# A change to a kernel

A Trainium2 kernel in Tile. Each change is traced through the code before it is run; then its result is given, and at the end why.

## The inputs

The reference program's inputs, by name, type and shape:

~~~text
L0_attn_x: float32 [2, 1024, 128]
L0_attn_wq: float32 [1024, 128]
L0_attn_w_kv_down: float32 [64, 128]
L0_attn_w_k_up: float32 [1024, 64]
L0_attn_w_v_up: float32 [1024, 64]
L0_attn_wo: float32 [128, 1024]
L0_ffn_Wg: float32 [128, 6]
L0_ffn_bg: float32 [6]
L0_ffn_W1: float32 [6, 128, 256]
L0_ffn_b1: float32 [6, 256]
L0_ffn_W2: float32 [6, 256, 128]
L0_ffn_b2: float32 [6, 128]
L1_attn_w_qc: float32 [128, 32]
L1_attn_w_qup: float32 [32, 512]
L1_attn_w_k: float32 [128, 64]
L1_attn_w_v: float32 [128, 64]
L1_attn_g_qnorm: float32 [64]
L1_attn_g_knorm: float32 [64]
L1_attn_w_gate: float32 [64, 3]
L1_attn_b_gate: float32 [3]
L1_attn_sink_logit: float32 [8]
L1_attn_w_out_group: float32 [2, 256, 64]
L1_attn_w_out: float32 [128, 128]
L1_ffn_m1: float32 [128, 64]
L1_ffn_m2: float32 [64, 8, 64]
L1_ffn_mb: float32 [8, 64]
L1_ffn_w1: float32 [128, 8, 64]
L1_ffn_w2: float32 [64, 8, 128]
L1_ffn_b2: float32 [128]
L2_attn_norm_w: float32 [128]
L2_attn_Wq: float32 [128, 1024]
L2_attn_Wkv: float32 [128, 2048]
L2_attn_Wo: float32 [1024, 128]
L2_attn_q_gamma: float32 [16, 64]
L2_attn_k_gamma: float32 [16, 64]
L2_ffn_router_w: float32 [128, 8]
L2_ffn_w1: float32 [8, 128, 512]
L2_ffn_b1: float32 [8, 512]
L2_ffn_w2: float32 [8, 512, 128]
L2_ffn_b2: float32 [8, 128]
L2_ffn_gamma: float32 [8, 128]
L2_ffn_beta: float32 [8, 128]
L3_attn_Wz: float32 [128, 128]
L3_attn_bz: float32 [128]
L3_attn_Wh: float32 [128, 128]
L3_attn_bh: float32 [128]
L3_attn_swish_beta: float32 []
L3_attn_ln_gamma: float32 [128]
L3_attn_ln_beta: float32 [128]
L3_ffn_ln1_weight: float32 [128]
L3_ffn_ln1_bias: float32 [128]
L3_ffn_ln2_weight: float32 [128]
L3_ffn_ln2_bias: float32 [128]
L3_ffn_qkv_weight: float32 [192, 128]
L3_ffn_proj_weight: float32 [128, 128]
L3_ffn_router_weight: float32 [8, 128]
L3_ffn_moe_w1: float32 [8, 128, 256]
L3_ffn_moe_w2: float32 [8, 256, 128]
~~~

## The kernel

This version passes the check below. Parts that the changes do not touch are left out, as marked.

~~~python
from collections import deque
from contextlib import ExitStack
from functools import partial
import numpy as np
import concourse.bass as bass
import concourse.tile as tile
from concourse import mybir
from concourse._compat import with_exitstack
F32 = mybir.dt.float32
I32 = mybir.dt.int32
BF16 = mybir.dt.bfloat16
AF = mybir.ActivationFunctionType
ALU = mybir.AluOpType
AX = mybir.AxisListType
PSUM = bass.MemoryType.PSUM
P = 128
NT = 16
TB = 8
NC = 4
S = 1024
NEG = -1.0e30
BIG = 3.0e38
HALVES = (slice(0, 64), slice(64, 128))
class Ctx:
    PAUSE = 3.0
    def __init__(self, tc, dram):
        self.tc, self.nc, self.dram = tc, tc.nc, dram
        self.threads = []
        self.now = 0.0
    def load(self, pool, name, eng=None, rows=None):
        src = self.dram[name]
# ... lines 32 to 38 left out
    def pool(self, name, bufs=1, side=None):
        return self.tc.tile_pool(name=name, bufs=bufs, side=side, reuse_waits="tile")
    def pair(self, name):
        return self.psum.tile([P, 2, 512], F32, tag="pair", name=name, bufs=2)
    def long(self, name):
        return self.psum.tile([P, 512], F32, tag="long", name=name, bufs=2)
    def bank(self, name):
        return self.psum.tile([P, 512], F32, tag="bank", name=name, bufs=2)
    def later(self, key, pieces):
        self.threads.append([key, deque(pieces), self.now])
    def tick(self, us, width=2):
        self.now += us
        for thread in self.threads[:width]:
            self.advance(thread)
# ... lines 53 to 62 left out
    def waits(self, key):
        return any(t[0] == key for t in self.threads)
    def need(self, key):
        for thread in [t for t in self.threads if t[0] == key]:
            self.advance(thread, True)
# ... lines 68 to 72 left out
def inv_sqrt(c, out, in_, scale, eps):
    v = c.nc.vector
    shape = list(in_.shape)
    flat = int(np.prod(shape[1:]))
    t = c.act.tile(shape, F32, tag=f"nw{flat}", name="nw", bufs=2)
    h = c.act.tile(shape, F32, tag=f"nh{flat}", name="nh", bufs=2)
    v.tensor_scalar(h, in_, scale, eps, ALU.mult, ALU.add)
    v.tensor_scalar(out.bitcast(I32), h.bitcast(I32), -0.5, float(0x5F3759DF), ALU.mult, ALU.add)
    for _ in range(3):
        v.tensor_mul(t, out, out)
        v.scalar_tensor_tensor(t, h, -0.5, t, ALU.mult, ALU.mult)
        v.scalar_tensor_tensor(out, t, 1.5, out, ALU.add, ALU.mult)
# ... lines 85 to 94 left out
def norm_stats(c, r, xs, *scales):
# ... lines 96 to 103 left out
    for k, (scale, eps) in enumerate(scales):
        rs = c.act.tile([P, 4], F32, tag=f"ln_rs{k}", name="ln_rs", bufs=4)
        off = c.act.tile([P, 4], F32, tag=f"ln_off{k}", name="ln_off", bufs=4)
        inv_sqrt(c, rs, var, scale / P, eps)
# ... lines 108 to 117 left out
def by_feature(c, k, src, scale=None, bias=None):
    nc = c.nc
    pt = c.bank("pt")
    for j in range(4):
        nc.tensor.transpose(pt[:, j * P : (j + 1) * P], src[:, j, :], c.ident)
    xT = c.act.tile([P, 512], F32, tag="xT", name="xT", bufs=5)
    if scale is None:
        evac(nc, k, xT, pt)
    elif bias is None:
        nc.scalar.mul(xT, pt, scale)
    else:
        nc.scalar.activation(xT, pt, AF.Identity, scale=scale, bias=bias)
    return xT
def norm_pieces(c, r, q, scale=1.0, eps=1e-5, weight=None, by=2):
# ... lines 132 to 136 left out
    def turn():
        r["xT"] = by_feature(c, q if by == 2 else 0, r["xn"], weight)
    return [partial(norm_stats, c, r, xs, (scale, eps)), 4.5, apply, 4.0, turn, 2.0]
def top2(c, v, n, rows=(None, None)):
    nc = c.nc
    rev = c.rev8[:, 8 - n : 8].unsqueeze(1).to_broadcast([P, 4, n])
    def largest(x, k):
# ... lines 144 to 146 left out
        nc.vector.tensor_reduce(m, x, AX.X, ALU.max)
        nc.vector.tensor_tensor(eq, x, m.unsqueeze(2).to_broadcast([P, 4, n]), ALU.is_equal)
        nc.vector.tensor_tensor(eq, eq, rev, ALU.mult)
        nc.vector.tensor_reduce(f, eq, AX.X, ALU.max)
        row = eq if rows[k - 1] is None else rows[k - 1]
        nc.vector.tensor_tensor(row, eq, f.unsqueeze(2).to_broadcast([P, 4, n]), ALU.is_equal)
# ... lines 153 to 158 left out
def router_logits(c, r, w, n, bias=None):
    nc = c.nc
    pl = c.bank("pl")[:, 0 : 4 * n].rearrange("p (t n) -> p t n", t=4)
    for t in range(4):
        nc.tensor.matmul(pl[:, t, :], lhsT=r["xT"][:, t * P : (t + 1) * P], rhs=w, start=True, stop=True)
# ... lines 164 to 166 left out
    else:
        nc.vector.tensor_tensor(lg, pl, bias.unsqueeze(1).to_broadcast([P, 4, n]), ALU.add)
    return lg
def pair_gates(c, lg, n, rows=(None, None), values=(None, None)):
# ... lines 171 to 175 left out
    def end():
# ... lines 177 to 180 left out
        nc.vector.tensor_tensor(g, o1, v1.unsqueeze(2).to_broadcast([P, 4, n]), ALU.mult)
        nc.vector.tensor_tensor(h, o2, v2.unsqueeze(2).to_broadcast([P, 4, n]), ALU.mult)
# ... lines 183 to 185 left out
def gate_pieces(c, r, q, router, n, rows, bias=None, places=lambda: ()):
    nc = c.nc
    def gates():
        r["end"] = pair_gates(c, router_logits(c, r, router, n, bias), n, *places())
    def gates_end():
        r["g"] = r.pop("end")()
    def turn():
# ... lines 193 to 199 stand in the diff
        for j in range(4):
            nc.tensor.matmul(pb[:, j, :], lhsT=r["gT"][:, j * P : (j + 1) * P], rhs=rows, start=True, stop=True)
        xs = c.x[:, 4 * q : 4 * q + 4, :]
        nc.vector.tensor_add(xs, xs, pb)
    return [gates, 5.0, gates_end, 4.0, turn, 2.0, add, 0.1]
def experts(c, pool, rs, w1, w2, b1, func, n, hc, combine, key, us, width=2):
    nc = c.nc
    def hidden(q, e):
        hT = pool.tile([P, hc, 512], F32, tag="hT", name="hT", bufs=2)
        for k in range(0, hc, 2):
            ph = c.pair("ph")
            for a in range(2):
                nc.tensor.matmul(
                    ph[:, a, :], lhsT=w1[:, e, (k + a) * P : (k + a + 1) * P], rhs=rs[q]["xT"], start=True, stop=True
# ... lines 214 to 222 left out
        py = c.long("py").rearrange("p (j d) -> p j d", j=4)
# ... lines 224 to 234 left out
    for q in range(NC):
        c.need((key, q))
        for e in range(n):
# ... lines 238 to 241 left out
            c.tick(us, width)
    output(*last)
    c.tick(us, width)
def add_gated(c, rs, tile_of, n, done):
    def combine(q, e, py):
# ... lines 247 to 249 left out
        if e == n - 1:
            done(q)
# ... lines 252 to 267 left out
def l0_weights(c, pool):
    names = "Wg W1 b1 W2 b2".split()
    w = {n: c.load(pool, f"l0f_{n}") for n in names}
    w["bg"] = c.load(pool, "l0f_bg", rows=P)
    for n in "wq wo".split():
# ... lines 273 to 276 left out
    for r, k in ((slice(0, 64), "wku"), (slice(64, 128), "wkur")):
        c.nc.sync.dma_start(out=w["wkd"][:, r], in_=c.dram["l0a_wkd"])
        c.nc.sync.dma_start(out=w["wk"][r, :], in_=c.dram[f"l0a_{k}"])
        c.nc.sync.dma_start(out=w["wv"][r, :], in_=c.dram["l0a_wvu"])
    w["cs"] = pool.tile([P, 2, S], F32, tag="cs", name="cs")
    for k, n in enumerate(("cos", "sin")):
        c.nc.sync.dma_start(out=w["cs"][:, k, :], in_=c.dram[f"l0a_{n}"])
# ... lines 284 to 286 left out
def l0_ffn(c, w, rs, key, done):
    with c.pool("l0f") as pool:
        experts(
            c, pool, rs, w["W1"], w["W2"], w["b1"], AF.Gelu, 6, 2, add_gated(c, rs, in_order, 6, done), key, 4.0
        )
BLOCKS = ((0, 0), (1, 0), (1, 1))
def l0_attn(c, w, rs, key, done):
    nc = c.nc
    with c.pool("l0a", 2) as pool:
        bank, two_banks = c.bank, c.pair
        def latent(b):
# ... lines 298 to 300 left out
            for q in range(2):
                c.need((key, 2 * b + q))
                nc.tensor.matmul(pl[:, q, :], lhsT=w["wkd"], rhs=rs[2 * b + q]["xT"], start=True, stop=True)
            flat = pl.rearrange("p q s -> p (q s)")
            nc.scalar.mul(latk, flat, 0.125)
            nc.vector.tensor_copy(lat, flat)
            return lat, latk
        def values(lat, d):
            v = pool.tile([P, TB, 256], F32, tag="v", name="v")
            def piece(j):
                pv = two_banks("pv")
                for a, r in enumerate(HALVES):
                    nc.tensor.matmul(
                        pv[:, a, 0:256],
# ... lines 315 to 319 left out
                evac(nc, j // 2, v[:, j : j + 2, :], pv[:, :, 0:256])
            return v, [partial(piece, j) for j in range(0, TB, 2)]
        def project(b, latk, p):
# ... lines 323 to 330 left out
            def queries():
                pr = two_banks("pr")
                for q in range(2):
                    nc.tensor.matmul(pr[:, q, :], lhsT=w["wq"][:, cols], rhs=rs[2 * b + q]["xT"], start=True, stop=True)
# ... lines 335 to 347 left out
            return qk, [queries, partial(keys, 0), partial(turned, 0), partial(turned, 1), partial(keys, 1)]
        def scores(u, n, i):
# ... lines 350 to 367 left out
            if diag:
                own = ps[:, :, W - P : W]
                nc.vector.tensor_tensor(own, own, c.causal.unsqueeze(1).to_broadcast([P, 2, P]), ALU.add)
            nm = u["nm"][:, n, i, :]
            nc.vector.tensor_reduce(nm, ps[:, :, :W], AX.X, ALU.max, negate=True)
# ... lines 373 to 380 left out
        def turn(u, n, j):
            lo = j if BLOCKS[n][0] == BLOCKS[n][1] else 0
            pTs = []
            for h in range(2):
                pt = bank("ptp")
# ... lines 386 to 406 left out
        def ratios(u, n):
# ... lines 408 to 410 left out
            else:
# ... lines 412 to 416 left out
                nc.vector.tensor_tensor(f, t.unsqueeze(1).to_broadcast([P, 2, 8]), nm, ALU.subtract)
# ... lines 418 to 421 left out
                nc.vector.tensor_tensor(ri, f, t.unsqueeze(1).to_broadcast([P, 2, 8]), ALU.mult)
            for m in (0,) if n == 0 else (1, 2):
                u["wide", m] = pool.tile([P, 4, 2, 64], F32, tag="wide", name="wide")
                nc.gpsimd.tensor_copy(u["wide", m], u["ri"][:, m].unsqueeze(3).to_broadcast([P, 4, 2, 64]))
        def divide(u, n):
            pr = bank("pr")
# ... lines 428 to 442 left out
        def output(b, us):
            def piece(i):
                py = bank("py")[:, 0:256].rearrange("p (j d) -> p j d", j=2)
# ... lines 446 to 454 left out
                xs = c.x[:, b * TB + i : b * TB + i + 2, :]
                nc.vector.tensor_add(xs, xs, py)
                if us[3]["p"] == 7 and i % 4 == 2:
                    done(2 * b + i // 4)
            return [partial(piece, i) for i in range(0, TB, 2)]
        units = [dict(b=b, p=p) for b in range(2) for p in range(8)]
        steps = [(u, n, i) for u in units for n in range(3) for i in range(4)]
# ... lines 462 to 474 left out
        def begin(k):
            pieces, vp = start(units[k + 1])
# ... lines 477 to 480 left out
        pieces, vp = start(units[0])
        for piece in pieces + vp:
            piece()
        for k in range(len(units)):
            if k + 1 < len(units):
                later[12 * k + 2].append(partial(begin, k))
            for n in range(3):
                later[12 * k + 4 * n + 9].append(partial(divide, units[k], n))
            for n, step in ((0, 7), (1, 12)):
                later[12 * k + step].append(partial(ratios, units[k], n))
        for s in range(len(later)):
# ... lines 492 to 499 left out
            c.tick(3.4)
            if s % 48 == 47 + 5 - 48 and s > 48:
                k = (s - 5) // 12
                for d, piece in zip((2, 3, 6, 8), output(units[k]["b"], units[k - 3 : k + 1])):
                    later[s + d].append(piece)
def l1_weights(c, pool):
    w = {n: c.load(pool, f"l1f_{n}", c.nc.scalar) for n in "m1 m2mb w1 w2".split()}
    w["b2"] = pool.tile([3, P], BF16, tag="l1f_b2", name="l1f_b2")
    with c.pool("parts1") as work:
        three_parts(c, work, c.load(work, "l1f_b2", c.nc.scalar, rows=3), w["b2"])
    for n in "qc qup kv gq gk gate out".split():
        w[n] = c.load(pool, f"l1a_{n}", c.nc.scalar)
    w["og"] = pool.tile([P, 4, 64], F32, tag="l1a_og", name="l1a_og")
    for g, r in enumerate(HALVES):
        for a, s in enumerate(HALVES):
# ... lines 515 to 522 stand in the diff
def l1_ffn(c, w, rs, key, done, ticks=1):
    nc = c.nc
    with c.pool("l1f", 2) as pool:
        def latent(q):
            c.need((key, q))
            lr = pool.tile([65, 512], F32, tag="lr", name="lr")
            nc.gpsimd.memset(lr[64:65, :], 1.0)
            pl = c.bank("pl")[0:64, :]
            nc.tensor.matmul(pl, lhsT=w["m1"], rhs=rs[q]["xT"], start=True, stop=True)
            nc.scalar.copy(lr[0:64, :], pl)
            rs[q]["lr"] = lr
        def choose(t):
# ... lines 535 to 537 left out
            nc.tensor.matmul(pr[:, 1, :], lhsT=rs[t // 4]["xT"][:, s_], rhs=w["w1"], start=True, stop=True)
# ... lines 539 to 541 left out
            nc.vector.tensor_reduce(mx, pm, AX.X, ALU.max)
            nc.vector.tensor_tensor(eq, pm, mx.unsqueeze(2).to_broadcast([P, 8, 64]), ALU.is_equal)
            nc.gpsimd.tensor_mul(eq, eq, w["rev"].unsqueeze(1).to_broadcast([P, 8, 64]))
# ... lines 545 to 547 left out
        def first(eq, av):
            fi = pool.tile([P, 8], F32, tag="fi", name="fi")
            nc.vector.tensor_reduce(fi, eq, AX.X, ALU.max)
            nc.gpsimd.tensor_sub(eq, eq, fi.unsqueeze(2).to_broadcast([P, 8, 64]))
        def chosen(eq, av):
            nc.vector.scalar_tensor_tensor(av, eq.rearrange("p j y -> p (j y)"), 0.0, av, ALU.is_equal, ALU.mult)
        def output(t, av):
            pt = c.bank("pt")
# ... lines 556 to 560 left out
        def add(t, aT):
# ... lines 562 to 566 left out
            if t % 4 == 3:
                done(t // 4)
        latent(0)
        av, aT = {}, {}
        for t in range(NT + 5):
            if 0 <= t - 1 < NT:
                first(*av[t - 1])
# ... lines 574 to 579 left out
            if ticks > 1:
                c.tick(5.0 / ticks)
            if 0 <= t - 4 < NT:
                aT[t - 4] = output(t - 4, av.pop(t - 4)[1])
            if ticks > 2:
                c.tick(5.0 / ticks)
            if 0 <= t - 5 < NT:
                add(t - 5, aT.pop(t - 5))
            c.tick(5.0 / ticks)
def l1_keep(c, keep, w):
# ... lines 590 to 599 left out
    for b in range(2):
        s = {"b": b}
        for n, shape in dict(qT=[4, S], kT=[S], v=[TB, 64], vx=[TB, 64], kc=[64], gt=[TB, 8, 3]).items():
            s[n] = keep.tile([P] + shape, F32, tag=f"{n}{b}", name=n)
        nc.gpsimd.memset(s["kc"], 0.0)
        nc.gpsimd.memset(s["vx"], 0.0)
        k["seqs"].append(s)
    return k
def l1_attn_prep(c, w, rs, work, k, q):
    nc = c.nc
    r, s = rs[q], k["seqs"][q // 2]
    qT, kT, v, vx, kc, gt = (s[n] for n in "qT kT v vx kc gt".split())
    j0 = q % 2 * 4
# ... lines 613 to 620 stand in the diff
    def heads(j):
        hd = r["hd"][:, j, 0:9, :]
        s_ = slice(j * P, (j + 1) * P)
        pq = c.pair("pq")
        nc.tensor.matmul(pq[:, 0, :], lhsT=r["qcT"][:, s_], rhs=w["qup"], start=True, stop=True)
# ... lines 626 to 637 stand in the diff
            nc.vector.tensor_tensor(mc[:, :, a, :], ro[:, :, a, :], cs, ALU.mult)
            nc.gpsimd.tensor_tensor(ms[:, :, a, :], ro[:, :, a, :], sn, ALU.mult)
# ... lines 640 to 650 stand in the diff
        hd, s_ = r["hd"][:, j], slice((j0 + j) * P, (j0 + j + 1) * P)
        pt = c.pair("pt")
        for p in range(5):
            nc.tensor.transpose(
                pt[:, p // 4, (p % 4) * P : (p % 4 + 1) * P],
                hd[:, 2 * p : 2 * p + 2, :].rearrange("p h d -> p (h d)"),
                c.ident,
# ... lines 658 to 660 left out
    def gates():
        pg = c.bank("pg")[:, 0:96].rearrange("p (j g) -> p j g", j=4)
# ... lines 663 to 672 left out
        nc.vector.tensor_tensor(
            gf,
            pg.rearrange("p j (h g) -> p (j h) g", g=3),
            w["bgate"].unsqueeze(1).to_broadcast([P, 32, 3]),
# ... lines 677 to 682 left out
        nc.vector.tensor_reduce(gs, gf, AX.X, ALU.add)
        nc.vector.tensor_scalar(gs, gs, 1e-6, None, ALU.max)
        nc.vector.reciprocal(gs, gs)
        nc.vector.tensor_tensor(gf, gf, gs.unsqueeze(2).to_broadcast([P, 32, 3]), ALU.mult)
        for a, rows in enumerate(HALVES):
            km = kc[rows, 32 * a + 4 * j0 : 32 * a + 4 * j0 + 16]
            part = kT[rows, j0 * P : (j0 + 4) * P].rearrange("p (n s) -> p n s", s=32)
            nc.vector.tensor_reduce(km, part, AX.X, ALU.add)
# ... lines 691 to 707 stand in the diff
        two_banks = c.pair
        def small(name):
            return c.long(name)[:, 0:256]
        def negated_scores(out, in_, bias, first, least):
            nc.vector.tensor_tensor_reduce(out, in_, bias, -1.0, first, ALU.add, ALU.min, least)
        def blocks(u):
# ... lines 714 to 723 left out
            u["sw"] = work.tile([P, 8, 256], F32, tag="sw", name="sw")
            nc.gpsimd.memset(u["sw"][:, :, 32 : (64 if i else 128)], 0.0)
            sc = work.tile([P, 8, 33], F32, tag="sc", name="sc")
            nc.gpsimd.tensor_copy(sc[:, :, 32:33], w["sink"].unsqueeze(2))
            nc.vector.tensor_tensor(
                sc[:, :, 0:32], pc, w["compm"][:, i, :].unsqueeze(1).to_broadcast([P, 8, 32]), ALU.add
            )
            mx = work.tile([P, 8], F32, tag="cmx", name="cmx")
            nc.vector.tensor_reduce(mx, sc, AX.X, ALU.max)
            ec = work.tile([P, 8, 33], F32, tag="ec", name="ec", bufs=1)
            nc.vector.tensor_tensor(ec, sc, mx.unsqueeze(2).to_broadcast([P, 8, 33]), ALU.subtract)
            nc.scalar.activation(ec, ec, AF.Exp)
            cd = work.tile([P, 8], F32, tag="cd", name="cd")
            nc.vector.tensor_reduce(cd, ec, AX.X, ALU.add)
            nc.vector.reciprocal(cd, cd)
            nc.vector.tensor_mul(cd, cd, u["gt"][:, i, :, 0])
            if i == 0:
                nc.vector.tensor_scalar(cd, cd, w["anyb"], None, ALU.mult)
            nc.vector.tensor_tensor(
                u["sw"][:, :, 0:32], ec[:, :, 0:32], cd.unsqueeze(2).to_broadcast([P, 8, 32]), ALU.mult
            )
            u["sc"] = sc
        def choice(u, hs):
            if u["i"] < 4:
                return
# ... lines 749 to 755 stand in the diff
                nc.vector.max(m8, sc[:, h, 0:32])
                nc.vector.match_replace(wk[:, h, :], m8, sc[:, h, 0:32], -BIG)
                n8 = work.tile([P, 8], F32, tag="n8", name="n8", bufs=4)
                nc.vector.max(n8, wk[:, h, :])
# ... lines 760 to 767 stand in the diff
            bw = (i + 1) * P - lo
            if g == 0:
                u["nw"] = work.tile([P, 8], F32, tag="nw", name="nw")
                u["rw"] = work.tile([P, 8], F32, tag="rw", name="rw")
                u["es"] = work.tile([P, 8], F32, tag="es", name="es")
            ps = two_banks("psw")
# ... lines 774 to 783 left out
            for k in range(2):
                for a in range(2):
                    h = 4 * g + 2 * k + a
                    out = u["sw"][:, h, 256 - bw :]
                    negated_scores(
                        out, ps[:, a, 256 * k : 256 * k + bw], w["band"][:, 192 - bw :], nsink[:, h : h + 1], u["nw"][:, h : h + 1]
# ... lines 790 to 800 left out
            nc.gpsimd.tensor_tensor(sw, sw, rw.unsqueeze(2).to_broadcast([P, 4, bw]), ALU.mult)
        def scores(u, p, a):
# ... lines 803 to 818 left out
            for k in range(2):
                h = 2 * p + k
                out, in_ = u["pe"][:, h, 512 * a : 512 * a + n], ps[:, k, :n]
                first = u["nm"][:, h, 0:1] if a else BIG
                least = u["nm"][:, h, a : a + 1]
                if i < 4:
                    negated_scores(out, in_, cm[:, 512 - n :], first, least)
                else:
                    blk = lambda x: x.rearrange("p (n s) -> p n s", s=32)
                    bias = u["sb"][:, h, 16 * a : 16 * a + n // 32].unsqueeze(2).to_broadcast([P, n // 32, 32])
                    negated_scores(blk(out), blk(in_), bias, first, least)
# ... lines 830 to 844 left out
            nc.gpsimd.tensor_add(own, own, u["sw"][:, hs, P : 2 * P])
        turned = [0]
        def turn(u, j):
            x = u["sw"][:, :, 0:P] if j > u["i"] else u["pe"][:, :, j * P : (j + 1) * P]
            pTs = []
            for g in range(2):
                pt = c.bank("pt")
# ... lines 852 to 858 left out
        def mix(u, j, first, last):
            if first:
                u["po"] = c.long("po")
            for g, r in enumerate(HALVES):
                lhsT = u["vx"][:, u["i"], :] if j > u["i"] else u["v"][:, j, :]
                nc.tensor.matmul(u["po"][r, :], lhsT=lhsT, rhs=u["pT"][j][g], start=first, stop=last)
# ... lines 865 to 876 left out
        def output(u):
            py = small("py")[:, 0:P]
            nc.tensor.matmul(py, lhsT=u["yT"], rhs=w["out"], start=True, stop=True)
            xs = c.x[:, u["b"] * TB + u["i"], :]
            nc.vector.tensor_add(xs, xs, py)
            if u["i"] % 4 == 3:
                done(2 * u["b"] + u["i"] // 4)
        units = [dict(s, i=i) for s in seqs for i in range(TB)]
# ... lines 885 to 888 left out
        def queue(u):
            js = [u["i"] + 1] + list(range(u["i"] + 1))
            for k, j in enumerate(js):
                def step(k=k, j=j):
                    turn(u, j)
                    if k:
                        mix(u, js[k - 1], k == 1, False)
                pending.append(step)
# ... lines 897 to 902 stand in the diff
            window(u, 1)
            slots = [(p, a) for p in range(4) for a in range(1 + (u["i"] >= 4))]
            left = len(pending)
            for k, (p, a) in enumerate(slots):
# ... lines 907 to 912 stand in the diff
                        hs = [h for h in range(8) if (k - 1) * step <= h < k * step]
                        if hs:
                            choice(units[n + 1], hs)
                while len(pending) > left - (k + 1) * left // len(slots):
                    mix_step()
                c.tick(4.4)
            queue(u)
        while pending:
            mix_step()
TILES = 23
GROUPS = [range(i, min(i + 4, TILES)) for i in range(0, TILES, 4)]
def l2_consts(c, pool):
    w = {n: c.load(pool, f"l2f_{n}") for n in "router beta".split()}
    nc = c.nc
    shapes = dict(iota=[P], lower=[8, 8], pidx=[1], tcol=[2, 8])
    w |= {n: pool.tile([P] + shape, F32, tag=n, name=n) for n, shape in shapes.items()}
    w["before"] = pool.tile([P, P], BF16, tag="before", name="before")
    nc.vector.tensor_scalar(w["before"], c.causal, -1.0, None, ALU.is_lt)
    pi = c.bank("pi")
    nc.tensor.matmul(pi[:, 0:P], lhsT=c.ones16, rhs=w["before"], start=True, stop=True)
    nc.tensor.matmul(pi[:, P : P + 1], lhsT=w["before"], rhs=c.ones16[:, 0:1], start=True, stop=True)
# ... lines 934 to 938 left out
    nc.vector.tensor_tensor(
        w["lower"],
        eight.unsqueeze(2).to_broadcast([P, 8, 8]),
        eight.unsqueeze(1).to_broadcast([P, 8, 8]),
        ALU.is_gt,
    )
    return w
def l2_attn_weights(c, pool):
    w = {n: c.load(pool, f"l2a_{n}") for n in "wq wkv wo norm gq gk".split()}
# ... lines 948 to 951 left out
def l2_sets(c, dpool):
    t = dpool.tile([P, 8, 772], F32, tag="sets", name="sets")
    for cols, src in (
        (slice(0, 512), c.dram["l2f_w1"]),
        (slice(512, 516), c.dram["l2f_b1"].rearrange("p (e k) -> p e k", k=4)),
        (slice(516, 644), c.dram["l2f_b2"].rearrange("o (e d) -> o e d", d=P).to_broadcast([P, 8, P])),
        (slice(644, 772), c.dram["l2f_gamma"].rearrange("o (e d) -> o e d", d=P).to_broadcast([P, 8, P])),
# ... lines 959 to 961 left out
def l2_half(c, dpool, name, qs):
    h = {"name": name, "qs": qs, "ready": 0, "then": []}
# ... lines 964 to 966 left out
def l2_ffn_prep(c, w, keep, h, a):
    nc = c.nc
    q, r = h["qs"][a], {}
    tiles = slice(4 * a, 4 * a + 4)
    norm = norm_pieces(c, r, q, by=8)
    def begin():
        if "o" not in h:
            h["o"] = keep.tile([P, 2, TB, 8], F32, tag="ho", name="ho", bufs=2)
            h["g"] = keep.tile([P, 2, TB], F32, tag="hg", name="hg", bufs=2)
    def store():
        nc.sync.dma_start(out=h["xd"][512 * a : 512 * a + 512, :].rearrange("(j p) d -> p j d", p=P), in_=r["xn"])
    def chosen():
        h["ready"] += 1
        if h["ready"] == 2:
# ... lines 981 to 986 left out
def l2_route(c, w, keep, h):
# ... lines 988 to 991 left out
    def wide(a, n):
        return a.unsqueeze(1).to_broadcast([P, n, a.shape[1]])
    def long(a, n):
        return a.unsqueeze(2).to_broadcast([P, a.shape[1], n])
    def pairs():
        r["m"] = tile_([TB, 8], "m", BF16)
        nc.vector.tensor_add(r["m"], h["o"][:, 0], h["o"][:, 1])
    def count():
        m = r["m"]
        r["pc"] = c.bank("pc")
        ahead = r["pc"][:, 0:64].rearrange("p (t e) -> p t e", t=TB)
        nc.tensor.matmul(ahead, lhsT=w["before"], rhs=m, start=True, stop=False, skip_group_check=True)
        for t in range(TB - 1):
            rhs = m[:, t : t + 1, :].to_broadcast([P, TB - 1 - t, 8])
            nc.tensor.matmul(
                ahead[:, t + 1 :, :], lhsT=c.ones16, rhs=rhs, start=False, stop=(t == TB - 2), skip_group_check=True
            )
        nc.tensor.matmul(
            r["pc"][:, 64:128].rearrange("p (t e) -> p t e", t=TB), lhsT=c.ones16, rhs=m, start=True, stop=True,
            skip_group_check=True,
        )
    def places():
        iota = w["iota"]
        cnt, tiles, base, end = (tile_([8], n) for n in ("cnt", "tiles", "base", "end"))
        sq, sl3 = tile_([8, 8], "sq"), tile_([TB, 8], "sl3")
        nc.vector.tensor_reduce(cnt, r["pc"][:, 64:128].rearrange("p (t e) -> p e t", t=TB), AX.X, ALU.add)
        nc.vector.scalar_tensor_tensor(sq, long(cnt, 8), 1.0 / P, wide(iota[:, 0:8], 8), ALU.mult, ALU.is_gt)
        nc.vector.tensor_reduce(tiles, sq, AX.X, ALU.add)
        nc.vector.tensor_tensor(
            sq, wide(tiles, 8), w["lower"], ALU.mult
        )
        nc.vector.tensor_reduce(base, sq, AX.X, ALU.add)
        nc.vector.tensor_add(end, base, tiles)
        nc.vector.scalar_tensor_tensor(
            sl3, wide(base, TB), float(P), r["pc"][:, 0:64].rearrange("p (t e) -> p t e", t=TB), ALU.mult, ALU.add
        )
        os_ = tile_([2, TB, 8], "os")
        nc.vector.tensor_tensor(os_, h["o"], sl3.unsqueeze(1).to_broadcast([P, 2, TB, 8]), ALU.mult)
        r["sl"] = tile_([16], "sl")
        nc.vector.tensor_reduce(r["sl"], os_.rearrange("p k t e -> p (k t) e"), AX.X, ALU.add)
# ... lines 1032 to 1035 left out
        nc.vector.tensor_reduce(ex, ex3, AX.X, ALU.add)
# ... lines 1037 to 1052 left out
    def invert():
        pt = r["pt"] = c.bank("pt")[:, 0:48]
# ... lines 1055 to 1064 left out
class L2Experts:
    def __init__(self, c, sets, pool, keep, halves):
# ... lines 1067 to 1069 left out
        self.tiles = [(n, j) for n in range(len(self.groups)) for j in range(len(self.groups[n][1]))]
# ... lines 1071 to 1073 left out
        halves[0]["then"] = [partial(self.begin, 1, 2), 2.5, partial(self.begin, 2, 4)]
# ... lines 1075 to 1100 left out
        for name, cols, bufs in (("w1b1", slice(0, 516), 7), ("b2g", slice(516, 772), 10)):
# ... lines 1102 to 1110 left out
    def ahead(self, k):
        h = self.groups[self.tiles[k][0]][0]
        if "tok" not in h:
            for a in range(2):
                self.c.need(("half", h["qs"][a]))
            self.c.need(("route", h["name"]))
# ... lines 1117 to 1120 left out
    def run(self, back):
        c, nc, groups, tiles = self.c, self.nc, self.groups, self.tiles
        xT, expert, two = {}, {}, {}
        with c.pool("l2s", 2) as pool:
            def turn(n):
                h, g = groups[n]
                pt = c.bank("pt")
                for j in range(len(g)):
                    nc.tensor.transpose(pt[:, j * P : (j + 1) * P], self.xg[n][:, j, :], c.ident)
                xT[n] = pool.tile([P, 512], F32, tag="xgT", name="xgT")
                evac(nc, n, xT[n][:, 0 : len(g) * P], pt[:, 0 : len(g) * P])
# ... lines 1132 to 1202 left out
def l2_back(c, keep, h, parts, step):
    nc = c.nc
    pieces = [[], []]
    for p, (a, j, done) in enumerate(parts):
        tiles = [(u, v) for u in range(2)[a] for v in range(4)[j]]
        b = {}
        def fetch(k, lo, tiles=tiles, b=b):
# ... lines 1210 to 1215 left out
        def add(a=a, j=j, tiles=tiles, b=b, done=done):
# ... lines 1217 to 1220 left out
            flat = lambda t: t.rearrange("p k n -> p (k n)")
# ... lines 1222 to 1239 left out
class L2Attention:
    def __init__(self, c, w, rs, key, side):
        self.c, self.w, self.rs, self.key, self.side = c, w, rs, key, side
        self.pool = None
    def project(self, b, f):
        c, nc, w, rs = self.c, self.c.nc, self.w, self.rs
        side, bank = self.side, c.bank
# ... lines 1247 to 1250 left out
        ssq = side.tile([P, TB, 2, 4], F32, tag="hsq", name="hsq", bufs=2)
        rq = side.tile([P, TB, 2, 4], F32, tag="hrq", name="hrq", bufs=2)
        def product(j):
            c.need((self.key, 2 * b + j // 4))
            lhsT = rs[2 * b + j // 4]["xT"][:, j % 4 * P : (j % 4 + 1) * P]
            pv = bank("pv")[:, 0:256]
# ... lines 1257 to 1269 left out
            sq = side.tile([P, 2, 4, 64], F32, tag="sq", name="sq", bufs=1)
# ... lines 1271 to 1291 left out
    def first(self, a):
# ... lines 1293 to 1302 left out
    def run(self, done, room, even):
        c, nc, w = self.c, self.c.nc, self.w
        with c.pool("l2a", 2) as pool:
            self.pool = pool
            bank, halves = c.bank, HALVES
# ... lines 1308 to 1383 left out
            ready = self.ready
            before, ended, outs = None, None, []
            for n, (b, f) in enumerate(groups):
                (tr, v), aoT = ready, [pool.tile([P, S], F32, tag="aoT", name="aoT", bufs=3) for _ in range(2)]
                slots = [[] for _ in range(16)]
                if n + 1 < len(groups):
                    ready, first, second = self.project(*groups[n + 1])
# ... lines 1391 to 1441 left out
def l3_ffn_prep(c, w, rs, work, q):
# ... lines 1443 to 1455 left out
    def project(s):
        if s == 0:
            r["qkv"] = work.tile([P, 2, 2, 192], F32, tag="qkv", name="qkv")
        pq = c.bank("pq")[:, 0:384].rearrange("p (t f) -> p t f", t=2)
# ... lines 1460 to 1465 left out
    def one(s, lo, t):
        return r["qkv"][:, s, t, lo : lo + 32].rearrange("p (h d) -> p h d", h=4).unsqueeze(2).to_broadcast([P, 4, 4, 8])
    def scores():
# ... lines 1469 to 1472 left out
        for t in range(2):
            k = dk[:, t, :].rearrange("p (h d) -> p h d", h=4).unsqueeze(2).to_broadcast([P, 4, 4, 8])
            nc.vector.tensor_tensor(heads(pr)[:, t], heads(qkv[:, 1, :, 0:P])[:, t], k, ALU.mult)
        r["sc"] = work.tile([P, 2, 16], F32, tag="sc", name="sc")
        nc.vector.tensor_reduce(
            r["sc"].rearrange("p t h -> p (t h)"), pr.rearrange("p t (h d) -> p (t h) d", d=8), AX.X, ALU.add
        )
        nc.scalar.activation(r["sc"], r["sc"], AF.Tanh, scale=0.5 / 8**0.5)
        nc.vector.tensor_scalar(r["sc"], r["sc"], 0.5, 0.5, ALU.mult, ALU.add)
    def mix():
# ... lines 1483 to 1485 left out
        r["at"] = work.tile([P, 4, P], F32, tag="at", name="at")
        for t in range(2):
            first, second = (heads(r["at"][:, 2 * s : 2 * s + 2, :])[:, t] for s in range(2))
            nc.gpsimd.tensor_copy(first, one(0, 160, t))
            v = dv[:, t, :].rearrange("p (h d) -> p h d", h=4).unsqueeze(2).to_broadcast([P, 4, 4, 8])
            wt = r["sc"][:, t, :].rearrange("p (h r) -> p h r", h=4).unsqueeze(3).to_broadcast([P, 4, 4, 8])
            nc.vector.tensor_tensor(second, v, wt, ALU.mult)
            nc.vector.tensor_add(second, second, first)
    def turn_mix():
        r["aT"] = by_feature(c, 0, r["at"])
    def add():
        pp = c.bank("pp").rearrange("p (j d) -> p j d", j=4)
# ... lines 1498 to 1508 left out
    def turn2():
        r["xT"] = by_feature(c, q, r["zn"], w["ln2w"], w["ln2b"])
    def gates():
        lg = router_logits(c, r, w["router"], 8)
        mx = work.tile([P, 4], F32, tag="gmx", name="gmx")
        wide = lambda a: a.unsqueeze(2).to_broadcast([P, 4, 8])
        nc.vector.tensor_reduce(mx, lg, AX.X, ALU.max)
        nc.vector.tensor_tensor(lg, lg, wide(mx), ALU.subtract)
        nc.scalar.activation(lg, lg, AF.Exp)
        nc.vector.tensor_reduce(mx, lg, AX.X, ALU.add)
# ... lines 1519 to 1524 left out
    return [
        partial(norm_stats, c, r, x, (1.0, e), (1.0 + e, e * e)),
# ... lines 1527 to 1533 left out
        partial(project, 0),
        partial(project, 1),
# ... lines 1536 to 1542 left out
        partial(norm_stats, c, r, hidden, (1.0, e)),
# ... lines 1544 to 1552 left out
def l3_ffn(c, w, rs, key, done):
    with c.pool("l3f") as pool:
        experts(
            c, pool, rs, w["w1"], w["w2"], None, AF.Gelu_apprx_tanh, 8, 2, add_gated(c, rs, places, 8, done), key,
            3.6, width=3,
        )
def l3_attn_pieces(c, w, work, state, q):
# ... lines 1560 to 1566 left out
    def turn():
        r["xT"] = by_feature(c, q, r["xn"])
    def gate():
        pr = c.pair("pz")
        for a, n in enumerate(("Wz", "Wh")):
            nc.tensor.matmul(pr[:, a, :], lhsT=w[n], rhs=r["xT"], start=True, stop=True)
# ... lines 1573 to 1579 left out
    def scan():
        h = state["h"] = work.tile([P, 2, 256], F32, tag="h", name="h")
        for b in range(2):
            s_ = slice(256 * b, 256 * b + 256)
            first = 0.0 if q == 0 else state["last"][:, b, 255:256]
            nc.vector.tensor_tensor_scan(h[:, b, :], r["a"][:, s_], r["u"][:, s_], first, ALU.mult, ALU.add)
        state["last"] = h
        sg = work.tile([P, 512], F32, tag="sg", name="sg")
        flat = h.rearrange("p b t -> p (b t)")
        nc.scalar.activation(sg, flat, AF.Tanh, scale=w["sb2"])
        r["y"] = work.tile([P, 512], F32, tag="y", name="y")
        nc.vector.scalar_tensor_tensor(r["y"], sg, 1.0, flat, ALU.add, ALU.mult)
    def turn_y():
        pt = c.bank("pt")
# ... lines 1594 to 1599 left out
    def add():
        nc.gpsimd.tensor_mul(r["yt"], r["yt"], w["lg"].unsqueeze(1).to_broadcast([P, 4, P]))
        nc.gpsimd.tensor_add(r["yt"], r["yt"], w["lb"].unsqueeze(1).to_broadcast([P, 4, P]))
# ... lines 1603 to 1607 left out
    return [
        partial(norm_stats, c, r, x, (1.0, 1e-5)),
# ... lines 1610 to 1620 left out
        partial(norm_stats, c, r, y, (1.0, 1e-5)),
# ... lines 1622 to 1626 left out
def macaron(ctx: ExitStack, tc: tile.TileContext, dram: dict, out: bass.AP):
    nc = tc.nc
    c = Ctx(tc, dram)
# ... lines 1630 to 1632 left out
    x, y = (a.rearrange("(t p) d -> p t d", p=P) for a in (dram["x"], out))
    for q in range(NC):
# ... lines 1635 to 1646 left out
    def chunks():
        return [{} for _ in range(NC)]
    def follow(key, prep):
        return lambda q: c.later((key, q), prep(q))
# ... lines 1651 to 1655 left out
    c.psum = ctx.enter_context(tc.tile_pool(name="psum", bufs=1, space=PSUM))
    ctx.enter_context(tc.manual_schedule(engines={mybir.EngineType.PE}))
    with ExitStack() as s1:
        with tc.tile_pool(name="w0", bufs=1) as p0:
            w = l0_weights(c, p0)
            sets = l2_sets(c, dpool)
            r = [chunks() for _ in range(8)]
            for q in range(NC):
                follow("a", partial(l0_ffn_prep, c, w, r[0]))(q)
            l0_ffn(c, w, r[0], "a", follow("b", lambda q: norm_pieces(c, r[1][q], q)))
            l0_attn(c, w, r[1], "b", follow("c", partial(l0_ffn_prep, c, w, r[2])))
            w1 = l1_weights(c, s1.enter_context(c.pool("w1", side="right")))
# ... lines 1668 to 1678 stand in the diff
        wa = l2_attn_weights(c, s2.enter_context(c.pool("w2a")))
        def halves(n, parts):
            hs = [l2_half(c, dpool, f"{n}{k}", qs) for k, qs in enumerate(parts)]
            def prep(q):
                h = next(h for h in hs if q in h["qs"])
                c.later(("half", q), l2_ffn_prep(c, w2, keep2, h, h["qs"].index(q)))
            return hs, prep
# ... lines 1686 to 1689 left out
        l1_ffn(c, w1, r[5], "f", prep1, 3)
    even = ctx.enter_context(ExitStack())
    attn = L2Attention(c, wa, r[6], "h", even.enter_context(c.pool("l2e", side="right")))
    def prep_attn(q):
        first = [lambda: c.later(("first", q), attn.first(q))] if q < 2 else []
        c.later(("h", q), l2_attn_prep(c, wa, r[6], q) + first)
    e1.run(
        lambda k: ([(slice(a, a + 1), slice(0, 4), partial(prep_attn, h1[k]["qs"][a])) for a in range(2)], (4, 1)[k])
# ... lines 1698 to 1706 left out
    work = ctx.enter_context(c.pool("l3", 2))
# ... lines 1708 to 1712 left out
    e2[0].run(
        lambda k: (
            [(slice(0, 2), slice(2 * m, 2 * m + 2), partial(both_places, 2 * k + m)) for m in range(2)], (4, 4)[k]
# ... lines 1716 to 1719 left out
def _constants():
# ... lines 1721 to 1723 left out
    k["causal"] = np.where(t <= q, 0.0, NEG).astype(f)
# ... lines 1725 to 1729 left out
    k["l0a_cos"] = np.tile(np.cos(ang).T, (4, 1)).astype(f)
    k["l0a_sin"] = np.tile(sign * np.tile(np.sin(ang).T, (2, 1)), (2, 1)).astype(f)
    inv = (f(1.0) / f(10000.0) ** (np.arange(16, dtype=f) * f(2.0) / f(32))).astype(f)
    ang = (pos[:, None] * inv[None, :]).astype(f)
    by_tile = lambda a: a.reshape(TB, P, -1).transpose(1, 0, 2)
    k["l1c_cos"] = by_tile(np.cos(ang).astype(f))
    k["l1c_sin"] = by_tile(np.sin(ang).astype(f))
    back = q + 64 - np.arange(192)[None, :]
    k["l1c_band"] = np.where((back >= 0) & (back < 64), 0.0, NEG).astype(f)
    n = np.arange(32)[None, :]
    valid = (n + 1) * 32 - 1 <= np.arange(S)[:, None]
    some = valid.any(-1, keepdims=True)
    k["l1c_compm"] = by_tile(np.where(valid | ~some, 0.0, NEG).astype(f))
    k["l1c_anyb"] = some[:P].astype(f)
    tok = np.arange(S).reshape(TB, P).T[:, :, None]
    k["l1c_blk"] = np.tile((tok // 32 == n[None]) / 32.0, (1, 1, 4)).astype(f)
    k["l1c_rev"] = np.tile(np.arange(64, 0, -1, dtype=f), (P, 1))
    return k
def _layouts(i):
# ... lines 1749 to 1752 left out
    def expert(pre, w1, w2, b1=None):
        e, _, hid = w1.shape
        d[f"{pre}1"] = w1.transpose(1, 0, 2)
# ... lines 1756 to 1784 left out
    for n in "ln1w:ln1_weight ln1b:ln1_bias ln2w:ln2_weight ln2b:ln2_bias".split():
        s, o = n.split(":")
        d[f"l3f_{s}"] = col(a[f"L3_ffn_{o}"])
    for n in "qkv proj router".split():
# ... lines 1789 to 1795 left out
def kernel(**inputs):
# ... lines 1797 to 1799 left out
    arrays, dram = {}, {}
    for name, a in (_constants() | _layouts(inputs)).items():
        a = np.ascontiguousarray(a)
        arrays[f"in_{name}"] = a
        dram[name] = nc.dram_tensor(f"in_{name}", a.shape, mybir.dt.from_np(a.dtype), kind="ExternalInput").ap()
    out = nc.dram_tensor("out_x", (NT * P, P), F32, kind="ExternalOutput").ap()
    with tile.TileContext(nc) as tc:
        macaron(tc, dram, out)
    r = run_bass_kernel_spmd(nc, [arrays], core_ids=[0])
    return r.results[0]["out_x"].reshape(2, S, P)
~~~

## The check

Each version is built for the chip and then run in the instruction-level simulator with its race detector on. The run must end, and the outputs must be finite and agree with the reference within bounds. A version can fail by a data race, a semaphore race, a deadlock, NaN or inf, wrong values, a read of memory that it has not written, or a refusal by the build. The simulator fills memory that was never written with NaN and refuses most reads of bytes that still belong to an earlier tile. Tile gives a tile its slot at its first write; tiles of one tag take their slots in the order in which the code first writes them, while other ready work may be reordered; a deadlock over slots is found when the kernel is built.

## Change 1, to the kernel above

~~~diff
--- before.py
+++ after.py
@@ -193,7 +193,7 @@
         pg = c.bank("pg")[0:n, :]
         for j in range(4):
             nc.tensor.transpose(pg[:, j * P : (j + 1) * P], r["g"][:, j, :], c.ident)
-        r["gT"] = c.act.tile([n, 512], F32, tag="gT", name="gT", bufs=2)
+        r["gT"] = c.act.tile([n, 512], F32, tag="gT", name="gT")
         nc.scalar.copy(r["gT"], pg)
     def add():
         pb = c.bank("pb").rearrange("p (j d) -> p j d", j=4)
@@ -515,8 +515,10 @@
             c.nc.scalar.dma_start(out=w["og"][r, a::2, :], in_=c.dram["l1a_og"][s, g, :, :])
     for n in "bgate sink".split():
         w[n] = c.load(pool, f"l1a_{n}", c.nc.scalar, rows=P)
-    for n in "cos sin band compm anyb blk rev".split():
+    for n in "cos sin band compm anyb rev".split():
         w[n] = c.load(pool, f"l1c_{n}", c.nc.scalar)
+    w["blk"] = pool.tile([P, TB, 32], F32, tag="l1c_blk", name="l1c_blk")
+    c.nc.scalar.dma_start(out=w["blk"], in_=c.dram["l1c_blk"][:, :, 0:32])
     return w
 def l1_ffn_prep(c, w, rs, q):
     return norm_pieces(c, rs[q], q, by=8)
@@ -613,8 +615,7 @@
     def begin():
         r["hd"] = work.tile([P, 4, 10, 64], F32, tag="hd", name="hd")
         r["ssq"] = work.tile([P, 4, 9], F32, tag="ssq", name="ssq")
-        r["rq"] = work.tile([P, 4, 9], F32, tag="rq", name="rq")
-        r["qcT"] = work.tile([32, 512], F32, tag="qcT", name="qcT")
+        r["qcT"] = c.act.tile([P, 512], F32, tag="xT", name="qcT", bufs=5)[0:32, :]
         pc = c.bank("pc")[0:32, :]
         nc.tensor.matmul(pc, lhsT=w["qc"], rhs=r["xT"], start=True, stop=True)
         nc.scalar.copy(r["qcT"], pc)
@@ -626,12 +627,12 @@
         nc.tensor.matmul(pq[:, 1, 0:P], lhsT=r["xT"][:, s_], rhs=w["kv"], start=True, stop=True)
         nc.scalar.copy(hd.rearrange("p h d -> p (h d)"), pq.rearrange("p a s -> p (a s)")[:, 0:576])
         nc.scalar.copy(v[:, j0 + j, :], pq[:, 1, 64:128])
-        sq = work.tile([P, 9, 64], F32, tag="sq", name="sq")
-        nc.scalar.activation(sq, hd, AF.Square)
-        nc.vector.tensor_reduce(r["ssq"][:, j, :], sq, AX.X, ALU.add)
+        sq = work.tile([P, 2, 9, 2, 16], F32, tag="sq", name="sq")
+        flat = sq.rearrange("p n h a d -> p (n h a d)").rearrange("p (h d) -> p h d", h=9)
+        nc.scalar.activation(flat, hd, AF.Square)
+        nc.vector.tensor_reduce(r["ssq"][:, j, :], flat, AX.X, ALU.add)
         ro = hd[:, :, 0:32].rearrange("p h (a d) -> p h a d", a=2)
-        mc = work.tile([P, 9, 2, 16], F32, tag="mc", name="mc")
-        ms = work.tile([P, 9, 2, 16], F32, tag="ms", name="ms")
+        mc, ms = sq[:, 0], sq[:, 1]
         for a in range(2):
             cs = w["cos"][:, j0 + j, :].unsqueeze(1).to_broadcast([P, 9, 16])
             sn = w["sin"][:, j0 + j, :].unsqueeze(1).to_broadcast([P, 9, 16])
@@ -640,11 +641,11 @@
         nc.gpsimd.tensor_sub(ro[:, :, 0, :], mc[:, :, 0, :], ms[:, :, 1, :])
         nc.gpsimd.tensor_add(ro[:, :, 1, :], ms[:, :, 0, :], mc[:, :, 1, :])
         if j == 3:
-            inv_sqrt(c, r["rq"], r["ssq"], 1.0 / 64, 1e-6)
+            inv_sqrt(c, r["ssq"], r["ssq"], 1.0 / 64, 1e-6)
     def scale(j):
         hd = r["hd"][:, j]
         nc.vector.tensor_tensor(
-            hd[:, 0:9, :], hd[:, 0:9, :], r["rq"][:, j, :].unsqueeze(2).to_broadcast([P, 9, 64]), ALU.mult
+            hd[:, 0:9, :], hd[:, 0:9, :], r["ssq"][:, j, :].unsqueeze(2).to_broadcast([P, 9, 64]), ALU.mult
         )
         nc.gpsimd.tensor_copy(hd[:, 9, :], hd[:, 8, :])
     def turn(j):
@@ -691,17 +692,17 @@
             nc.vector.tensor_scalar(km, km, 1.0 / 32, None, ALU.mult)
         if j0 == 0:
             return
-        pv = c.bank("pv")[:, 0:64]
+        pv = c.bank("pv")[0:32, 0:64]
         for j in range(TB):
             nc.tensor.matmul(pv, lhsT=w["blk"][:, j, :], rhs=v[:, j, :], start=(j == 0), stop=(j == TB - 1))
-        nc.vector.tensor_copy(vx[0:32, :, :], pv[0:32, :].unsqueeze(1).to_broadcast([32, TB, 64]))
+        nc.vector.tensor_copy(vx[0:32, :, :], pv.unsqueeze(1).to_broadcast([32, TB, 64]))
         nc.gpsimd.tensor_copy(vx[64:128, 1:TB, :], v[64:128, 0 : TB - 1, :])
     h, s_, t = ([partial(f, j) for j in range(4)] for f in (heads, scale, turn))
     return norm_pieces(c, r, q) + [
         begin, None, h[0], h[1], None, h[2], h[3], None, None, s_[0], s_[1], None, s_[2], s_[3], None,
         t[0], t[1], None, t[2], t[3], None, gates,
     ]
-def l1_attn(c, w, kept, done):
+def l1_attn(c, w, kept, key, done):
     nc = c.nc
     seqs, nsink, cm = (kept[n] for n in ("seqs", "nsink", "cm"))
     with c.pool("l1w", 2) as work:
@@ -749,7 +750,7 @@
             sc = u["sc"]
             if hs[0] == 0:
                 u["wk"] = work.tile([P, 8, 32], F32, tag="wk", name="wk", bufs=1)
-                u["wl"] = work.tile([P, 8, 32], F32, tag="wl", name="wl", bufs=1)
+                u["wl"] = work.tile([P, 8, 32], F32, tag="wl", name="wl")
             wk, wl = u["wk"], u["wl"]
             for h in hs:
                 m8 = work.tile([P, 8], F32, tag="m8", name="m8", bufs=4)
@@ -760,8 +761,8 @@
                 nc.vector.match_replace(wl[:, h, :], n8, wk[:, h, :], -BIG)
             if hs[-1] < 7:
                 return
-            u["sb"] = work.tile([P, 8, 32], F32, tag="sb", name="sb")
-            nc.vector.tensor_scalar(u["sb"], wl, -2.0e38, NEG, ALU.is_gt, ALU.mult)
+            u["sb"] = wl
+            nc.vector.tensor_scalar(wl, wl, -2.0e38, NEG, ALU.is_gt, ALU.mult)
         def window(u, g):
             i = u["i"]
             lo = max(0, i * P - 64)
@@ -897,6 +898,10 @@
             pending.append(partial(mix, u, js[-1], False, True))
             pending.append(partial(inter, u))
             pending.append(partial(output, u))
+        def ready(u):
+            for q in (0, 1):
+                c.need((key, 2 * u["b"] + q))
+        ready(units[0])
         blocks(units[0])
         for n, u in enumerate(units):
             window(u, 0)
@@ -907,6 +912,8 @@
                 scores(u, p, a)
                 if n + 1 < len(units):
                     if k == 0:
+                        if units[n + 1]["i"] == 0:
+                            ready(units[n + 1])
                         blocks(units[n + 1])
                     else:
                         step = 8 // (len(slots) - 1) + 1
@@ -1668,11 +1675,14 @@
             l0_ffn(c, w, r[2], "c", follow("d", partial(l1_ffn_prep, c, w1, r[3])))
         with c.pool("l1k") as keep:
             kept = l1_keep(c, keep, w1)
-            with c.pool("l1h", 2) as work:
-                l1_ffn(c, w1, r[3], "d", follow("e", partial(l1_attn_prep, c, w1, r[4], work, kept)))
-                for q in range(NC):
-                    c.need(("e", q))
-            l1_attn(c, w1, kept, follow("f", partial(l1_ffn_prep, c, w1, r[5])))
+            with c.pool("l1h") as second:
+                with c.pool("l1g", 2) as first:
+                    def prep(q):
+                        return l1_attn_prep(c, w1, r[4], (first, second)[q // 2], kept, q)
+                    l1_ffn(c, w1, r[3], "d", follow("e", prep))
+                    for q in range(2):
+                        c.need(("e", q))
+                l1_attn(c, w1, kept, "e", follow("f", partial(l1_ffn_prep, c, w1, r[5])))
         keep2 = ctx.enter_context(c.pool("l2k"))
         w2 = l2_consts(c, keep2)
         s2 = ctx.enter_context(ExitStack())
~~~

### Trace

1. The hunks, in order.
- `gT`: `bufs=2` is dropped, so the tag takes the default of `c.act`.
- `blk` becomes a [P, 8, 32] tile loaded from columns 0:32 of the DRAM constant.
- `begin`: `rq` is removed; `qcT` becomes rows 0:32 of a tile of tag `xT` (5 slots).
- `heads`: `sq`, `mc` and `ms` share one [P, 2, 9, 2, 16] tile; `inv_sqrt` works in place on `ssq`; `scale` reads `ssq`.
- `pv` shrinks to [0:32, 0:64].
- `l1_attn` takes `key`; `wl` takes the pool default of 2 and serves as `sb`; `ready` calls `c.need`.
- The driver uses pool `l1h` (1 buffer) for chunks 2 and 3, and `l1g` (2 buffers) for chunks 0 and 1. Preparation of chunks 2 and 3 may run on into `l1_attn`.

2. `gT`. The default of `c.act` is on an unseen line; the worst case is one slot. With two threads, PE order can be turn 0, turn 1, add 0, add 1. The copy into the second `gT` waits for the matmuls of add 0. Meanwhile `pg` of turn 1 holds one bank; `pg` of turn 0 was freed by its copy, so `pb` of add 0 has a bank. Add 0 runs, the slot frees, copy 1 runs. `need` also takes chunks in ascending order. No cycle arises here.

3. `blk`. `tok // 32 == n[None]` is [128, 8, 32], tiled four times to 128 columns, so columns 0:32 hold one whole copy. `lhsT` is [128, 32], so the matmul writes 32 partitions, matching `pv`. Eight matmuls run in one group, start on j=0 and stop on j=7. The copy into `vx[0:32]` reads exactly those rows. The values are the same as before.

4. `sq`. 2·9·2·16 = 576 = 9·64, so `flat` covers the tile. Is `flat` still needed when `mc` and `ms` overwrite it? The reduction into `ssq` is its only reader and comes first in code; VectorE and GpSimd writes to the same tile get their WAR waits from Tile. `mc[:, :, a, :]` is [P, 9, 16], as before. Closed.

5. In-place `inv_sqrt(c, r["ssq"], r["ssq"], ...)`. The first instruction forms `h` from `in_`; the second overwrites `out` from `h`; the loop reads only `t`, `h` and `out`. `in_` is not read again. All four j are written by the time j == 3.

6. `wl` as `sb`. `tensor_scalar(wl, wl, ...)` is elementwise over identical patterns. `wl` of unit n+1 is filled while unit n reads its own: two live, two slots. Unit n+2 starts after the scores of unit n in code order. Closed.

7. `qcT` in tag `xT`. Are five slots enough? `tick` advances two threads by default, so two preparations hold at most two `xT` and two `qcT`. Early in `l1_ffn` chunk 0 adds two while r[3] chunks 2 and 3 may live: four. Once chunk 1 reaches `begin`, r[3] chunk 2 has been passed. In attention, the r[5] tiles come as threads queued behind "e". The count stays at or under five on the printed lines. Matmuls read only rows 0:32, which `nc.scalar.copy(r["qcT"], pc)` writes.

8. Data order. `ready(units[0])` finds chunks 0 and 1 already forced; `ready(units[n + 1])` at k == 0 of unit 7 forces chunks 2 and 3 before `blocks(units[8])`. Every piece writes sequence 1's keep tiles earlier in code than their readers.

9. Pool `l1h` with one buffer. `hd`, `ssq` and `sq` come from it for both chunks 2 and 3. `hd` of chunk 2 is first written in `heads(0)` and last read by the transposes of `turn(3)`. Chunk 3's `heads(0)` does `pq = c.pair("pq")`, then `nc.scalar.copy(hd..., pq...)`, the first write of its own `hd`. That write needs chunk 2's slot.

10. Can chunk 3 reach `heads` before chunk 2 finishes `turn`? If so: h[0] and h[1] of chunk 3 are emitted together, fill both `pair` slots, and their copies wait for `hd`. Chunk 2's `turn` needs `pt = c.pair("pt")`, a third pair. PE follows code order (`manual_schedule(engines={PE})`), so it stops at the next pair allocation, whether that is h[2], the attention's `psw` or the `pt` itself. The copies wait for `turn(3)`, `turn(3)` waits for a pair, and the pairs wait for the copies. That is a cycle over slots.

11. Does the interleaving occur? Chunk 2's thread is made at t = 16 (`add(t - 5)` with tile 11), chunk 3's at t = 20, 20 µs apart. From thread start, norm takes 10.5, h[0] comes at 13.5 and t[3] at 31.5, counting `PAUSE` = 3. If due times accumulate exactly, chunk 3's h[0] is due at 33.5 on chunk 2's clock, 2 µs after t[3], and threads advance in order: no cycle.

12. If each pause instead counts from the tick that ran the piece, every pause costs at least one 5.0 µs tick. Chunk 0 started at t = 8 reaches `gates` at t = 19. With width 2, chunk 2 then starts only at t = 20. After `need` clears chunk 1, chunk 3 starts at the first attention tick, one tick behind. Its h[0] and h[1] then come long before chunk 2's `turn`, and step 10 holds. `advance` is left out. The pause of 0.1 after `add` hints at the second form, since under exact accumulation it would hardly separate anything.

13. Space: `l1h` now lies beside `l1w`, about 10240 + 2304 + 144 bytes, against roughly 3 KiB from `blk`, 1 KiB from `wl` and `sb`, and possibly 2 KiB from `gT`. The total cannot be formed.

14. The arithmetic and data order hold. The weak place is the single `hd` slot shared by two threads that `tick` advances together, with only two `pair` slots. A slot deadlock at build is the likeliest failure; it depends on unseen pacing, and the exact-clock reading would let the version pass. A space refusal ranks behind.

Verdict before the run: it deadlocks (chance of passing: 45 in 100).

### Result

The version deadlocked.

~~~text
DeadlockException: Deadlock detected!
Tile sw_9237 (needed by I-9238, InstMemset from kernel.py::726) is waiting for a slot of tag 'sw' (without tag= or offset=, a tile's tag is its name) of pool 'l1w' (bufs=2); all of that tag's slots are held by sw_8756, sw_8928.
Tile sc_9800 (needed by I-9801, InstTensorCopy from kernel.py::728) is waiting for a slot of tag 'sc' (without tag= or offset=, a tile's tag is its name) of pool 'l1w' (bufs=2); all of that tag's slots are held by sc_9239, sc_9522.
Tile hd_8985 (needed by I-9064, InstTensorCopy from kernel.py::628) is waiting for a slot of tag 'hd' (without tag= or offset=, a tile's tag is its name) of pool 'l1h' (bufs=1); all of that tag's slots are held by hd_8854.
Tile ps_9089 (needed by I-9090, InstMatmult from kernel.py::813) is waiting for a slot of tag 'pair' of pool 'psum' (bufs=2); all of that tag's slots are held by pq_9061, pq_9075.
If the tiles on a line above must be live at the same time, raise bufs= for their tag or give some of them another tag.
  line 1816, in kernel: with tile.TileContext(nc) as tc:
~~~

## Trying a fix

Step 10 found this. `hd_8854` is chunk 2's and keeps the one `l1h` slot; `hd_8985` is chunk 3's, wanted by I-9064. `pq_9061` and `pq_9075` fill `pair`, so `ps_9089` stops PE at I-9090. The `sw` and `sc` lines follow from that stop.

~~~diff
--- before.py
+++ after.py
@@ -1679,5 +1679,6 @@
                 with c.pool("l1g", 2) as first:
                     def prep(q):
-                        return l1_attn_prep(c, w1, r[4], (first, second)[q // 2], kept, q)
+                        wait = [partial(c.need, ("e", 2))] if q == 3 else []
+                        return wait + l1_attn_prep(c, w1, r[4], (first, second)[q // 2], kept, q)
                     l1_ffn(c, w1, r[3], "d", follow("e", prep))
                     for q in range(2):
~~~

Chunk 3's first piece now forces all that is left of chunk 2, so the transposes of `turn(3)` precede chunk 3's `heads(0)` on PE, and the single `hd` slot frees without chunk 3. No space is added. The new risks are a `need` called from within a thread, which rests on the left-out `advance`, and a burst of chunk 2's pieces inside attention. Another slot cycle may have been hidden; passing is more likely than not. Chance of passing: 70 in 100.

The patched version passed the check.

The run confirms that running chunk 3 wholly after chunk 2 clears the cycle; it does not test the first version's other hunks alone, and the patched version was not run on a chip. The patch cures the fault but gives up the overlap of the two preparations, chunk 3's norm pieces included. Two narrower forms were not tried: the wait could stand just before `heads(0)`, or `hd` could take two slots in `l1h`, for 10240 bytes more per partition. The second would leave `ssq` and `sq` with one slot each, and whether the space suffices cannot be formed from the printed lines.

## Why change 1 failed

The deciding rule is one slot per buffer, filled in code order, together with a PE order that `manual_schedule(engines={mybir.EngineType.PE})` fixes: a reader that frees a slot must not stand on PE behind work that needs that slot filled anew. It comes from the code and the message. Before the change, `c.pool("l1h", 2)` and the forcing of all "e" threads before `l1_attn` protected these lines.

On a chip. The build stops while the instructions are being ordered, so no program exists and nothing reaches a chip.

The trace in hindsight. Step 10 decided it. Its list of next pair users, "h[2], the attention's `psw` or the `pt` itself", is incomplete: the blocked tile came from the attention's `scores`. Steps 11 and 12 left the pacing open because `advance` is left out; the result settles that the interleaving happens, which agrees with step 12, though its pacing rule was a guess from the pause of 0.1 after `add`. Steps 2 and 7 rested partly on unseen lines. Step 13's space doubt is settled: the patched version has the same pools and passed.

To carry over. When a change cuts the buffers of a pool for pieces that a scheduler runs from several threads at once, compare the thread width with the buffers, and follow the PE order of PSUM slots between the first write of the tile that waits for a slot and the last reader of the tile that holds it.
